# A change to a kernel

A Trainium2 kernel in Tile for eight cores. Each change is traced through the code before it is run; then its result is given, and at the end why.

## The reference

~~~python
import numpy as np
import jax
import jax.numpy as jnp
def _softmax(x, axis=-1):
    return jax.nn.softmax(x, axis=axis)
def _gelu(x):
    return jax.nn.gelu(x, approximate=True)
def _silu(x):
    return jax.nn.silu(x)
def _sigmoid(x):
    return jax.nn.sigmoid(x)
def _layernorm(x, axis=-1, eps=1e-05):
    m = jnp.mean(x, axis=axis, keepdims=True)
    v = jnp.var(x, axis=axis, keepdims=True)
    return (x - m) / jnp.sqrt(v + eps)
def _scatter_add(tgt, idx, src, axis=0):
    return tgt.at[idx].add(src)
def _segment_sum(src, seg, n):
    return jax.ops.segment_sum(src, seg, n)
kernel_name = 'mk_recurrent_d1_jaxref_r2_8f5a67'
def setup_float32(seed: int=0):
    np.random.seed(seed)
    _w = jnp.asarray
    def _L0_attn_setup():
        import jax, jax.numpy as jnp
        import numpy as np
        from jax import lax
        B, S, H = (8, 2048, 512)
        key = jax.random.key(0)
        ks = jax.random.split(key, 9)
        x = jax.random.normal(ks[0], (B, S, H), dtype=jnp.float32)
        time_decay = jax.random.normal(ks[1], (H,), dtype=jnp.float32) * 0.01
        time_mix_k = jnp.ones((H,), dtype=jnp.float32) * 0.5
        time_mix_v = jnp.ones((H,), dtype=jnp.float32) * 0.5
        time_mix_r = jnp.ones((H,), dtype=jnp.float32) * 0.5
        sc = 1.0 / np.sqrt(H)
        Wk = jax.random.uniform(ks[2], (H, H), jnp.float32, -sc, sc)
        Wv = jax.random.uniform(ks[3], (H, H), jnp.float32, -sc, sc)
        Wr = jax.random.uniform(ks[4], (H, H), jnp.float32, -sc, sc)
        Wo = jax.random.uniform(ks[5], (H, H), jnp.float32, -sc, sc)
        return {'x': x, 'time_decay': time_decay, 'time_mix_k': time_mix_k, 'time_mix_v': time_mix_v, 'time_mix_r': time_mix_r, 'Wk': Wk, 'Wv': Wv, 'Wr': Wr, 'Wo': Wo}
    _L0_attn_in = _L0_attn_setup()
    def _L0_ffn_setup():
        import jax, jax.numpy as jnp
        import numpy as np
        INT8_MAX = 127.0
        def _absmax_scale(x, axes):
            amax = jnp.max(jnp.abs(x), axis=axes, keepdims=True)
            return jnp.maximum(amax, 1e-12) / INT8_MAX
        key = jax.random.key(0)
        k1, k2 = jax.random.split(key)
        lhs = jax.random.normal(k1, (4, 4096, 512), dtype=jnp.float32)
        rhs = jax.random.normal(k2, (512, 512), dtype=jnp.float32)
        return {'lhs': lhs, 'rhs': rhs}
    _L0_ffn_in = _L0_ffn_setup()
    _d = {'L0_attn_x': _L0_attn_in['x'], 'L0_attn_time_decay': _L0_attn_in['time_decay'], 'L0_attn_time_mix_k': _L0_attn_in['time_mix_k'], 'L0_attn_time_mix_v': _L0_attn_in['time_mix_v'], 'L0_attn_time_mix_r': _L0_attn_in['time_mix_r'], 'L0_attn_Wk': _L0_attn_in['Wk'], 'L0_attn_Wv': _L0_attn_in['Wv'], 'L0_attn_Wr': _L0_attn_in['Wr'], 'L0_attn_Wo': _L0_attn_in['Wo'], 'L0_ffn_rhs': _L0_ffn_in['rhs']}
    _x0 = _d['L0_attn_x']
    _d['L0_attn_x'] = jax.random.normal(jax.random.fold_in(jax.random.key(0), 1), (8, 2048, 512), dtype=_x0.dtype)
    del _x0
    return _d
def reference_float32(L0_attn_x, L0_attn_time_decay, L0_attn_time_mix_k, L0_attn_time_mix_v, L0_attn_time_mix_r, L0_attn_Wk, L0_attn_Wv, L0_attn_Wr, L0_attn_Wo, L0_ffn_rhs):
    def _L0_attn_ref(x, time_decay, time_mix_k, time_mix_v, time_mix_r, Wk, Wv, Wr, Wo):
        import jax, jax.numpy as jnp
        import numpy as np
        from jax import lax
        B, S, H = (8, 2048, 512)
        d = jnp.exp(-jnp.exp(time_decay))
        b, s, h = x.shape
        def step(state, xt):
            new_state = xt + state * d
            return (new_state, state)
        init = jnp.zeros((b, h), dtype=x.dtype)
        _, prev = lax.scan(step, init, jnp.swapaxes(x, 0, 1))
        prev = jnp.swapaxes(prev, 0, 1)
        k_in = x * time_mix_k + prev * (1.0 - time_mix_k)
        v_in = x * time_mix_v + prev * (1.0 - time_mix_v)
        r_in = x * time_mix_r + prev * (1.0 - time_mix_r)
        _k = jnp.einsum('bsh,oh->bso', k_in, Wk)
        v = jnp.einsum('bsh,oh->bso', v_in, Wv)
        r = jax.nn.sigmoid(jnp.einsum('bsh,oh->bso', r_in, Wr))
        out = r * jnp.einsum('bsh,oh->bso', v, Wo)
        return out
    def _L0_ffn_ref(lhs, rhs):
        import jax, jax.numpy as jnp
        import numpy as np
        INT8_MAX = 127.0
        def _absmax_scale(x, axes):
            amax = jnp.max(jnp.abs(x), axis=axes, keepdims=True)
            return jnp.maximum(amax, 1e-12) / INT8_MAX
        lhs_scale = _absmax_scale(lhs, (2,))
        rhs_scale = _absmax_scale(rhs, (0,))
        q_lhs = jnp.clip(jnp.round(lhs / lhs_scale), -INT8_MAX, INT8_MAX).astype(jnp.int8)
        q_rhs = jnp.clip(jnp.round(rhs / rhs_scale), -INT8_MAX, INT8_MAX).astype(jnp.int8)
        acc = jax.lax.dot_general(q_lhs, q_rhs, (((2,), (0,)), ((), ())), preferred_element_type=jnp.int32)
        return acc.astype(jnp.float32) * lhs_scale * rhs_scale
    x = L0_attn_x
    xn = _layernorm(x, axis=-1)
    s = _L0_attn_ref(xn, L0_attn_time_decay, L0_attn_time_mix_k, L0_attn_time_mix_v, L0_attn_time_mix_r, L0_attn_Wk, L0_attn_Wv, L0_attn_Wr, L0_attn_Wo)
    g = _silu(_L0_ffn_ref(xn, L0_ffn_rhs))
    x = x + s * g
    return x
_drawn_inputs = setup_float32
def setup_float32(seed=0):
    import zlib
    import numpy as np
    out = dict(_drawn_inputs(seed))
    spreads = {'L0_attn_time_mix_k': (0.5, 0.2),
     'L0_attn_time_mix_v': (0.5, 0.2),
     'L0_attn_time_mix_r': (0.5, 0.2)}
    factors = {'L0_attn_time_decay': 8.0}
    for name, (base, spread) in spreads.items():
        noise = np.random.default_rng([zlib.crc32(name.encode()), seed]).standard_normal(out[name].shape)
        drawn = base * np.exp(spread * noise) if base else spread * noise
        out[name] = jnp.asarray(drawn.astype(out[name].dtype))
    for name, factor in factors.items():
        out[name] = (out[name] * factor).astype(out[name].dtype)
    return out
def setup_inputs():
    return {k: jnp.asarray(v).astype(jnp.bfloat16) for k, v in setup_float32(0).items()}
def reference(**inputs):
    out = reference_float32(**{k: v.astype(jnp.float32) for k, v in inputs.items()})
    return jax.tree.map(lambda v: v.astype(jnp.bfloat16), out)
~~~

## The kernel

This version passes the check below.

~~~python
from concourse import mybir
import concourse.bass as bass
from concourse.masks import make_identity
from concourse.libnrt import PhysicalAddress
from concourse.replica_groups import get_dma_mask_from_physical, logical_to_physical_core_id
A = mybir.AluOpType
AF = mybir.ActivationFunctionType
AX = mybir.AxisListType
BF, F16, F32 = mybir.dt.bfloat16, mybir.dt.float16, mybir.dt.float32
ET = mybir.EngineType
POOL, SP = ET.Pool, ET.SP
MAGIC = 1536.0
EPS = 2.0 ** -20
GROUPS = [(0, 1)] + [(t, 2) for t in range(1, 13, 2)] + [(13, 1), (14, 1), (15, 1)]
NGR = len(GROUPS)
def input_shard_spec():
    every = ("core_a", "core_b", "hbm")
    return {"L0_attn_x": (every, None, None), "L0_attn_Wr": (every, None), "L0_attn_Wo": (every, None), "L0_ffn_rhs": (None, every)}
def kernel(tc, ins, outs):
    with tc.manual_schedule(engines={ET.PE, ET.DVE, ET.Activation, ET.Pool, ET.SP}):
        body(tc, ins, outs)
def body(tc, ins, outs):
    nc = tc.nc
    V, S, G, T = nc.vector, nc.scalar, nc.gpsimd, nc.tensor
    out = outs[0]
    x_d = ins["L0_attn_x"]
    with tc.sbuf_pool(name="const", bufs=1) as cp, tc.sbuf_pool(name="xp", bufs=1) as xp, \
            tc.sbuf_pool(name="wk", bufs=2) as wk, \
            tc.psum_pool(name="pt", bufs=2) as pt, tc.psum_pool(name="pm", bufs=2) as pm, \
            tc.psum_pool(name="pa", bufs=2) as pa:
        wp = cp
        vec = cp.tile([12, 128], BF, name="vec")
        xs = xp.tile([128, 16, 512], BF, name="xs")
        def load_vec(eng, i, nm):
            eng.dma_start(out=vec[4 * i:4 * i + 4, :], in_=ins[nm][:].rearrange("(b p) -> b p", p=128))
        def load_x(a, b, eng=nc.sync):
            eng.dma_start(out=xs[:, a:b, :], in_=x_d[0, a * 128:b * 128, :].rearrange("(t p) c -> p t c", p=128))
        wv = wp.tile([128, 4, 512], BF, name="wv")
        wo = wp.tile([64, 512], BF, name="wo")
        wr = wp.tile([64, 512], BF, name="wr")
        rh = wp.tile([128, 4, 64], BF, name="rh")
        load_x(0, 1)
        load_vec(S, 2, "L0_attn_time_mix_r")
        load_vec(nc.sync, 1, "L0_attn_time_mix_v")
        load_vec(S, 0, "L0_attn_time_decay")
        nc.sync.dma_start(out=rh[:], in_=ins["L0_ffn_rhs"][:, :].rearrange("(b p) c -> p b c", p=128))
        S.dma_start(out=wr[:], in_=ins["L0_attn_Wr"][:, :])
        nc.sync.dma_start(out=wo[:], in_=ins["L0_attn_Wo"][:, :])
        load_x(1, 3)
        nc.sync.dma_start(out=wv[:], in_=ins["L0_attn_Wv"][:, :].rearrange("(b p) c -> p b c", p=128))
        load_x(3, 5)
        idh = cp.tile([128, 128], F16, name="idh")
        make_identity(nc, idh[:])
        idb = cp.tile([128, 128], BF, name="idb")
        V.tensor_copy(idb[:], idh[:])
        magic = cp.tile([128, 1], F32, name="magic")
        V.memset(magic[:], MAGIC)
        mhalf = cp.tile([128, 2], F32, name="mhalf")
        V.memset(mhalf[:], -0.5)
        zero = wp.tile([128, 512], BF, name="zero")
        V.memset(zero[:], 0.0)
        junk = cp.tile([128, 1], F32, name="junk")
        def warm(n):
            ps = pt.tile([128, 512], F32, name="ps", tag="tq", bufs=1)
            for _ in range(n):
                T.matmul(ps[:], lhsT=zero[:, :128], rhs=zero[:], start=True, stop=True)
        dec = cp.tile([128, 4], F32, name="dec")
        e1 = cp.tile([128, 4], F32, name="e1")
        tm = cp.tile([128, 8], F32, name="tm")
        sm = cp.tile([128, 8], F32, name="sm")
        ta = cp.tile([128, 8], F32, name="ta")
        ti = cp.tile([128, 8], F32, name="ti")
        rho = cp.tile([128, 8], F32, name="rho")
        dcs = [cp.tile([128, 4, 2], F16, name=f"dc{i}") for i in range(2)]
        for dc in dcs:
            G.memset(dc[:], 0.0)
        tah = cp.tile([128, 4], F32, name="tah")
        pv = pt.tile([128, 12], BF, name="pv", tag="tp", bufs=1)
        def cols_t():
            T.transpose(pv[:], vec[:], idb[:12, :12])
            S.activation(e1[:], pv[:, 0:4], AF.Exp)
            S.activation(dec[:], e1[:], AF.Exp, scale=-1.0)
            V.tensor_copy(tm[:], pv[:, 4:12])
        def cols_a():
            G.tensor_tensor(sm[:], tm[:], tm[:], op=A.mult)
            G.tensor_scalar(sm[:], sm[:], EPS * EPS, 2.0 * EPS, op0=A.is_lt, op1=A.mult)
            G.tensor_tensor(ta[:], tm[:], sm[:], op=A.add)
            G.tensor_scalar(tah[:], ta[:, 0:4], 0.5, 0.0, op0=A.mult, op1=A.add)
        def cols_b():
            G.tensor_scalar(rho[:], tm[:], -1.0, 1.0, op0=A.mult, op1=A.add)
            G.tensor_tensor(rho[:], rho[:], ti[:], op=A.mult)
            G.tensor_tensor(rho[:, 0:4], rho[:, 0:4], dec[:], op=A.subtract)
            G.tensor_tensor(rho[:, 4:8], rho[:, 4:8], dec[:], op=A.subtract)
        D = [dict() for _ in range(NGR)]
        def bn_stats(g):
            t0, n = GROUPS[g]
            D[g]["bs"] = [wk.tile([128, 6], F32, name="bs", bufs=4) for _ in range(n)]
            for t in range(n):
                V.bn_stats(D[g]["bs"][t][:], xs[:, t0 + t, :])
        def bn_aggr(g):
            mv = D[g]["mv"] = wk.tile([128, 2, 2], F32, name="mv", bufs=3)
            for t in range(GROUPS[g][1]):
                V.bn_aggr(mv[:, t, :], D[g]["bs"][t][:])
        def bn(g):
            bn_stats(g)
            bn_aggr(g)
        def pow_rstd(g):
            n = GROUPS[g][1]
            d = D[g]
            ve = wk.tile([128, 2], F32, name="ve")
            G.tensor_scalar(ve[:, :n], d["mv"][:, :n, 1], 1.0, 1e-5, op0=A.mult, op1=A.add)
            d["rstd"] = wk.tile([128, 2], F32, name="rstd")
            G.tensor_tensor(d["rstd"][:, :n], ve[:, :n], mhalf[:, :n], op=A.pow)
        def norm(g, eng):
            t0, n = GROUPS[g]
            d = D[g]
            mv = d["mv"]
            if "rstd" not in d:
                pow_rstd(g)
            rstd = d["rstd"]
            xn = d["xn"] = wk.tile([128, 2, 512], F16, name="xn", bufs=3)
            if eng is V:
                for t in range(n):
                    V.tensor_scalar(xn[:, t, :], xs[:, t0 + t, :], mv[:, t, 0:1], rstd[:, t:t + 1], op0=A.subtract, op1=A.mult)
                return
            nm = wk.tile([128, 2], F32, name="nm")
            G.tensor_scalar(nm[:, :n], mv[:, :n, 0], -1.0, 0.0, op0=A.mult, op1=A.add)
            for t in range(n):
                G.tensor_scalar(xn[:, t, :], xs[:, t0 + t, :], nm[:, t:t + 1], rstd[:, t:t + 1], op0=A.add, op1=A.mult)
        def amax(g, between=(lambda: None, lambda: None)):
            n = GROUPS[g][1]
            d = D[g]
            am = wk.tile([128, 2], F32, name="am")
            V.tensor_reduce(am[:, :n], d["xn"][:, :n, :], axis=AX.X, op=A.max, apply_absolute_value=True)
            between[0]()
            ls = d["ls"] = wk.tile([128, 2], F32, name="ls", bufs=4)
            V.tensor_scalar(ls[:, :n], am[:, :n], 1e-12, 1.0 / 127.0, op0=A.max, op1=A.mult)
            between[1]()
            c = d["c"] = wk.tile([128, 2], F32, name="c")
            V.reciprocal(c[:, :n], ls[:, :n])
        def quant(g):
            n = GROUPS[g][1]
            d = D[g]
            q = d["q"] = wk.tile([128, 2, 512], F16, name="q")
            for t in range(n):
                S.activation(q[:, t, :], d["xn"][:, t, :], AF.Identity, bias=magic[:], scale=d["c"][:, t:t + 1])
        def tr(g, src, hbs, ps):
            n = GROUPS[g][1]
            for hb in hbs:
                for t in range(n):
                    T.transpose(ps[:, hb, t * 128:(t + 1) * 128], D[g][src][:, t, hb * 128:(hb + 1) * 128], idh[:])
        def tx(g):
            d = D[g]
            d["tx"] = pt.tile([128, 4, 256], F16, name="ps", tag="tp", bufs=1)
            tr(g, "xn", range(4), d["tx"])
        def scan_init(g):
            d = D[g]
            d["st"] = wk.tile([128, 4, 258], F16, name="st", bufs=3)
            d["vi"] = wk.tile([128, 4, 256], BF, name="vi")
            d["ri"] = wk.tile([128, 4, 256], BF, name="ri")
        def carry(g):
            if g == 0:
                V.memset(D[g]["st"][:, :, 1:2], 0.0)
            else:
                last = D[g - 1]["st"][:, :, 1 + GROUPS[g - 1][1] * 128]
                G.tensor_tensor(dcs[g % 2][:, :, 0], last, dec[:], op=A.mult)
                G.tensor_copy(D[g]["st"][:, :, 1], last)
        def carry_in(g):
            if g:
                tx = D[g]["tx"][:, :, 0:2]
                V.tensor_tensor(tx, tx, dcs[g % 2][:], op=A.add)
        def scan(g, hb):
            d = D[g]
            N = GROUPS[g][1] * 128
            V.tensor_tensor_scan(d["st"][:, hb, 2:2 + N], dec[:, hb:hb + 1].to_broadcast([128, N]), d["tx"][:, hb, :N], 0.0, op0=A.mult, op1=A.add)
        def premix(g, nm, hb, eng):
            d = D[g]
            N = GROUPS[g][1] * 128
            k = {"vi": 0, "ri": 4}[nm]
            o, i, sc = d[nm][:, hb, :N], d["st"][:, hb, 1:1 + N], rho[:, k + hb:k + hb + 1]
            if eng is S:
                S.activation(o, i, AF.Copy, scale=sc)
            else:
                eng.tensor_scalar(o, i, sc, 1.0, op0=A.mult, op1=A.mult)
        def mix(g, nm, eng=V):
            d = D[g]
            N = GROUPS[g][1] * 128
            eng.tensor_tensor(d[nm][:, :, :N], d[nm][:, :, :N], d["st"][:, :, 2:2 + N], op=A.add)
        def tq(g):
            N = GROUPS[g][1] * 128
            d = D[g]
            d["qt"] = wk.tile([128, 4, 256], F16, name="qt")
            ps = pt.tile([128, 4, 256], F16, name="ps", tag="tq", bufs=1)
            tr(g, "q", range(4), ps)
            S.activation(d["qt"][:, :, :N], ps[:, :, :N], AF.Copy, bias=-MAGIC)
        piece = {k: wp.tile([128, 256], BF, name=f"p{k}") for k in "rgq"}
        full = {k: cp.tile([128, 8, 256], BF, name=f"f{k}") for k in "rgq"}
        Wt = {k: full[k][:].rearrange("p r (h o) -> p h r o", h=4) for k in "rgq"}
        ra = wp.tile([64, 1], F32, name="ra")
        rc = wp.tile([64, 1], F32, name="rc")
        rsc = wp.tile([64, 1], F32, name="rsc")
        rq = wp.tile([64, 512], F16, name="rq")
        rd = wp.tile([64, 512], BF, name="rd")
        woT = wp.tile([128, 4, 64], BF, name="woT")
        P = {}
        def blk(k):
            return piece[k][:].rearrange("p (h o) -> p h o", h=4)
        def to_cols(nm, src, pool):
            ps = P[nm] = pool.tile([128, 4, 64], BF, name="mm")
            for hb in range(4):
                T.transpose(ps[:, hb, :], src[:, hb * 128:(hb + 1) * 128], idb[:64, :64])
        def rhs_t():
            ps = P["rh"] = pa.tile([64, 512], BF, name="mm")
            for hb in range(4):
                T.transpose(ps[:, hb * 128:(hb + 1) * 128], rh[:, hb, :], idb[:])
        def bcast(col):
            return col.unsqueeze(2).to_broadcast([128, 4, 64])
        def gmm():
            ps = P["g"] = pm.tile([128, 4, 64], F32, name="mm")
            for hb in range(4):
                for jb in range(4):
                    T.matmul(ps[:, hb, :], lhsT=wv[:, jb, hb * 128:(hb + 1) * 128], rhs=woT[:, jb, :], start=(jb == 0), stop=(jb == 3))
        def mm(g, src, w):
            n = GROUPS[g][1]
            if src == "qt":
                ps = D[g]["acc"] = [pa.tile([128, 512], F32, name="mm") for _ in range(n)]
                outs_ = [p[:] for p in ps]
            else:
                ps = D[g]["mm", src] = pm.tile([128, 2, 512], F32, name="mm")
                outs_ = [ps[:, t, :] for t in range(n)]
            for t in range(n):
                for hb in range(4):
                    T.matmul(outs_[t], lhsT=D[g][src][:, hb, t * 128:(t + 1) * 128], rhs=Wt[w][:, hb], start=(hb == 0), stop=(hb == 3))
        def silu(g):
            d = D[g]
            d["gg"] = []
            for t in range(GROUPS[g][1]):
                gg = wk.tile([128, 512], BF, name="gg", bufs=4)
                d["gg"].append(gg)
                S.activation(gg[:], d["acc"][t][:], AF.Silu, scale=d["ls"][:, t:t + 1])
        def tanh(g):
            d = D[g]
            n = GROUPS[g][1]
            th = d["th"] = wk.tile([128, 2, 512], BF, name="th")
            S.activation(th[:, :n, :], d["mm", "ri"][:, :n, :], AF.Tanh, scale=0.5)
        def epi1(g):
            d = D[g]
            n = GROUPS[g][1]
            t1 = d["t1"] = wk.tile([128, 2, 512], BF, name="t1")
            V.scalar_tensor_tensor(t1[:, :n, :], d["th"][:, :n, :], 1.0, d["mm", "vi"][:, :n, :], op0=A.add, op1=A.mult)
        def epi2(g):
            d = D[g]
            d["u"] = []
            for t in range(GROUPS[g][1]):
                u = wk.tile([128, 512], BF, name="u", bufs=6)
                d["u"].append(u)
                V.tensor_tensor(u[:], d["t1"][:, t, :], d["gg"][t][:], op=A.mult)
        def resid(g, eng):
            t0, n = GROUPS[g]
            o = D[g]["o"] = wk.tile([128, 2, 512], BF, name="o", bufs=3)
            for t in range(n):
                eng.tensor_tensor(o[:, t, :], D[g]["u"][t][:], xs[:, t0 + t, :], op=A.add)
        land = [cp.tile([128, 7, 512], BF, name=f"l{t}") for t in range(16)]
        with tc.collective(replica_groups=[list(range(8))], shared_outs=[t[:] for t in land] + [full[k][:] for k in "rgq"], sems=19) as cc:
            def share(k):
                sem = cc.sems[16 + "rgq".index(k)]
                cc.remote_dma_broadcast_einops(full[k][:], piece[k][:], remote_sem=sem, repeat="R p f -> S p R f")
            def shared(k):
                cc.wait_inc(cc.sems[16 + "rgq".index(k)], 16, acquire=[full[k][:]])
            warm(4)
            bn(0)
            cols_t()
            pow_rstd(0)
            cols_a()
            rhs_t()
            to_cols("r", wr, pm)
            norm(0, V)
            V.tensor_tensor(blk("r"), P["r"][:], bcast(ta[:, 4:8]), op=A.mult)
            V.reciprocal(ti[:], ta[:])
            cols_b()
            share("r")
            tx(0)
            to_cols("o", wo, pa)
            S.copy(woT[:], P["o"][:])
            V.tensor_reduce(ra[:], P["rh"][:], axis=AX.X, op=A.max, apply_absolute_value=True)
            scan_init(0)
            carry(0)
            steps = [lambda: V.tensor_scalar(rsc[:], ra[:], 1e-12, 1.0 / 127.0, op0=A.max, op1=A.mult), lambda: V.reciprocal(rc[:], rsc[:]), lambda: None, lambda: None]
            for hb in range(4):
                scan(0, hb)
                premix(0, "ri", hb, S)
                steps[hb]()
                if hb == 1:
                    S.activation(rq[:], P["rh"][:], AF.Identity, bias=magic[:64], scale=rc[:])
            warm(6)
            V.tensor_scalar(rd[:], rq[:], -MAGIC, rsc[:], op0=A.add, op1=A.mult)
            to_cols("q", rd, pa)
            S.copy(blk("q"), P["q"][:])
            share("q")
            S.activation(junk[:], magic[:], AF.Silu)
            for hb in range(4):
                premix(0, "vi", hb, S)
            load_x(5, 9, S)
            load_x(9, 16, S)
            bn(1)
            pow_rstd(1)
            gmm()
            V.tensor_tensor(blk("g"), P["g"][:], bcast(tah[:]), op=A.mult)
            share("g")
            mix(0, "ri")
            shared("r")
            mm(0, "ri", "r")
            mix(0, "vi")
            norm(1, V)
            amax(0)
            scan_init(1)
            carry(1)
            shared("g")
            def slot(s, fin):
                n1, n2 = s + 1 < NGR, s + 2 < NGR
                if n1:
                    tx(s + 1)
                if s:
                    silu(s - 1)
                quant(s)
                if n2:
                    bn_stats(s + 2)
                if n1:
                    carry_in(s + 1)
                if n2:
                    bn_aggr(s + 2)
                    norm(s + 2, G)
                if n1:
                    for hb in range(2):
                        scan(s + 1, hb)
                        premix(s + 1, "ri", hb, S)
                if s:
                    epi2(s - 1)
                    fin(s - 1)
                    mm(s, "ri", "r")
                tq(s)
                if n1:
                    for hb in range(2, 4):
                        scan(s + 1, hb)
                        premix(s + 1, "ri", hb, S)
                    if n2:
                        scan_init(s + 2)
                        carry(s + 2)
                tanh(s)
                mm(s, "vi", "g")
                if n1:
                    for hb in range(4):
                        premix(s + 1, "vi", hb, S if hb < 2 else G)
                    mix(s + 1, "vi", G)
                    if s:
                        amax(s + 1, (lambda: mix(s + 1, "ri"), lambda: epi1(s)))
                    else:
                        mix(1, "ri")
                        amax(1, (lambda: epi1(0), lambda: None))
                else:
                    epi1(s)
                if not s:
                    shared("q")
                mm(s, "qt", "q")
            def send(k):
                t0, n = GROUPS[k]
                u = D[k]["u"]
                last = k >= NGR - 3
                if last:
                    resid(k, V)
                for arm in tc.SwitchCoreId([POOL, SP], n=128):
                    rank = arm.logical % 8
                    base = arm.logical - rank
                    phys = [logical_to_physical_core_id(base + r, arm.node_id_4) for r in range(8)]
                    dst = PhysicalAddress.from_phys(phys[0] % 128, node_id=arm.node_id_4)
                    masks = {r: get_dma_mask_from_physical(phys[r], phys[0]) for r in range(1, 8)}
                    rows = slice(t0 * 128, (t0 + n) * 128)
                    if rank:
                        for i in range(n):
                            t = t0 + i
                            cc.remote_dma_fused([bass.RemoteDMATransfer(
                                srcs=[u[i][:], xs[:, t, :]], alu_op=1, dma_engine_mask=masks[rank],
                                dsts=[bass.Dst(land[t][:, rank - 1, :], rid=dst.rid, pnc=dst.pnc, write_sem=cc.sems[t].sem)])])
                    else:
                        if k == 0:
                            cc.wait_entry_barrier(synchronizes=[])
                        if not last:
                            resid(k, G)
                        own = lambda: nc.sync.dma_start(out=out[0, rows, :].rearrange("(t p) c -> p t c", p=128), in_=D[k]["o"][:, :n, :])
                        if last:
                            own()
                        for t in range(t0, t0 + n):
                            cc.wait_inc(cc.sems[t], sum(m.bit_count() for m in masks.values()), acquire=[land[t][:]])
                            nc.sync.dma_start(out=out[1:8, t * 128:(t + 1) * 128, :].rearrange("r p c -> p r c"), in_=land[t][:])
                        if not last:
                            own()
            for s in range(NGR):
                slot(s, send)
            silu(NGR - 1)
            epi2(NGR - 1)
            send(NGR - 1)
~~~

## The check

Each version is built for the chip and then run in the instruction-level simulator with its race detector on. The run must end, and the outputs must be finite and agree with the reference within bounds. A version can fail by a data race, a semaphore race, a deadlock, NaN or inf, wrong values, a read of memory that it has not written, or a refusal by the build. The simulator fills memory that was never written with NaN and refuses most reads of bytes that still belong to an earlier tile. Tile gives a tile its slot at its first write; tiles of one tag take their slots in the order in which the code first writes them, while other ready work may be reordered; a deadlock over slots is found when the kernel is built.

## Change 1, to the kernel above

~~~diff
--- before.py
+++ after.py
@@ -36,18 +36,18 @@
         def load_x(a, b, eng=nc.sync):
             eng.dma_start(out=xs[:, a:b, :], in_=x_d[0, a * 128:b * 128, :].rearrange("(t p) c -> p t c", p=128))
         wv = wp.tile([128, 4, 512], BF, name="wv")
-        wo = wp.tile([64, 512], BF, name="wo")
-        wr = wp.tile([64, 512], BF, name="wr")
+        wo = wk.tile([128, 512], BF, name="wo", tag="u", bufs=6)[:64]
+        wr = wk.tile([128, 512], BF, name="wr", tag="u", bufs=6)[:64]
         rh = wp.tile([128, 4, 64], BF, name="rh")
         load_x(0, 1)
-        load_vec(S, 2, "L0_attn_time_mix_r")
+        load_vec(nc.sync, 2, "L0_attn_time_mix_r")
         load_vec(nc.sync, 1, "L0_attn_time_mix_v")
-        load_vec(S, 0, "L0_attn_time_decay")
+        load_vec(nc.sync, 0, "L0_attn_time_decay")
         nc.sync.dma_start(out=rh[:], in_=ins["L0_ffn_rhs"][:, :].rearrange("(b p) c -> p b c", p=128))
-        S.dma_start(out=wr[:], in_=ins["L0_attn_Wr"][:, :])
-        nc.sync.dma_start(out=wo[:], in_=ins["L0_attn_Wo"][:, :])
+        nc.sync.dma_start(out=wr, in_=ins["L0_attn_Wr"][:, :])
+        nc.sync.dma_start(out=wo, in_=ins["L0_attn_Wo"][:, :])
+        nc.sync.dma_start(out=wv[:], in_=ins["L0_attn_Wv"][:, :].rearrange("(b p) c -> p b c", p=128))
         load_x(1, 3)
-        nc.sync.dma_start(out=wv[:], in_=ins["L0_attn_Wv"][:, :].rearrange("(b p) c -> p b c", p=128))
         load_x(3, 5)
         idh = cp.tile([128, 128], F16, name="idh")
         make_identity(nc, idh[:])
@@ -76,21 +76,20 @@
             G.memset(dc[:], 0.0)
         tah = cp.tile([128, 4], F32, name="tah")
         pv = pt.tile([128, 12], BF, name="pv", tag="tp", bufs=1)
-        def cols_t():
+        def cols():
             T.transpose(pv[:], vec[:], idb[:12, :12])
+            V.tensor_copy(tm[:], pv[:, 4:12])
             S.activation(e1[:], pv[:, 0:4], AF.Exp)
             S.activation(dec[:], e1[:], AF.Exp, scale=-1.0)
-            V.tensor_copy(tm[:], pv[:, 4:12])
-        def cols_a():
-            G.tensor_tensor(sm[:], tm[:], tm[:], op=A.mult)
-            G.tensor_scalar(sm[:], sm[:], EPS * EPS, 2.0 * EPS, op0=A.is_lt, op1=A.mult)
-            G.tensor_tensor(ta[:], tm[:], sm[:], op=A.add)
-            G.tensor_scalar(tah[:], ta[:, 0:4], 0.5, 0.0, op0=A.mult, op1=A.add)
-        def cols_b():
-            G.tensor_scalar(rho[:], tm[:], -1.0, 1.0, op0=A.mult, op1=A.add)
-            G.tensor_tensor(rho[:], rho[:], ti[:], op=A.mult)
-            G.tensor_tensor(rho[:, 0:4], rho[:, 0:4], dec[:], op=A.subtract)
-            G.tensor_tensor(rho[:, 4:8], rho[:, 4:8], dec[:], op=A.subtract)
+            V.tensor_tensor(sm[:], tm[:], tm[:], op=A.mult)
+            V.tensor_scalar(sm[:], sm[:], EPS * EPS, 2.0 * EPS, op0=A.is_lt, op1=A.mult)
+            V.tensor_tensor(ta[:], tm[:], sm[:], op=A.add)
+            V.reciprocal(ti[:], ta[:])
+            V.tensor_scalar(rho[:], tm[:], -1.0, 1.0, op0=A.mult, op1=A.add)
+            V.tensor_tensor(rho[:], rho[:], ti[:], op=A.mult)
+            V.tensor_scalar(tah[:], ta[:, 0:4], 0.5, 0.0, op0=A.mult, op1=A.add)
+            V.tensor_tensor(rho[:, 0:4], rho[:, 0:4], dec[:], op=A.subtract)
+            V.tensor_tensor(rho[:, 4:8], rho[:, 4:8], dec[:], op=A.subtract)
         D = [dict() for _ in range(NGR)]
         def bn_stats(g):
             t0, n = GROUPS[g]
@@ -199,8 +198,8 @@
         ra = wp.tile([64, 1], F32, name="ra")
         rc = wp.tile([64, 1], F32, name="rc")
         rsc = wp.tile([64, 1], F32, name="rsc")
-        rq = wp.tile([64, 512], F16, name="rq")
-        rd = wp.tile([64, 512], BF, name="rd")
+        rq = wk.tile([128, 512], F16, name="rq", tag="u", bufs=6)[:64]
+        rd = wk.tile([128, 512], BF, name="rd", tag="u", bufs=6)[:64]
         woT = wp.tile([128, 4, 64], BF, name="woT")
         P = {}
         def blk(k):
@@ -213,8 +212,9 @@
             ps = P["rh"] = pa.tile([64, 512], BF, name="mm")
             for hb in range(4):
                 T.transpose(ps[:, hb * 128:(hb + 1) * 128], rh[:, hb, :], idb[:])
-        def bcast(col):
-            return col.unsqueeze(2).to_broadcast([128, 4, 64])
+        def evac(k, col):
+            for hb in range(4):
+                S.activation(blk(k)[:, hb, :], P[k][:, hb, :], AF.Copy, scale=col[:, hb:hb + 1])
         def gmm():
             ps = P["g"] = pm.tile([128, 4, 64], F32, name="mm")
             for hb in range(4):
@@ -241,7 +241,7 @@
         def tanh(g):
             d = D[g]
             n = GROUPS[g][1]
-            th = d["th"] = wk.tile([128, 2, 512], BF, name="th")
+            th = d["th"] = wk.tile([128, 2, 512], BF, name="th", bufs=1)
             S.activation(th[:, :n, :], d["mm", "ri"][:, :n, :], AF.Tanh, scale=0.5)
         def epi1(g):
             d = D[g]
@@ -252,76 +252,101 @@
             d = D[g]
             d["u"] = []
             for t in range(GROUPS[g][1]):
-                u = wk.tile([128, 512], BF, name="u", bufs=6)
+                u = wk.tile([128, 512], BF, name="u", tag="u", bufs=6)
                 d["u"].append(u)
                 V.tensor_tensor(u[:], d["t1"][:, t, :], d["gg"][t][:], op=A.mult)
         def resid(g, eng):
             t0, n = GROUPS[g]
-            o = D[g]["o"] = wk.tile([128, 2, 512], BF, name="o", bufs=3)
+            o = D[g]["o"] = wk.tile([128, 2, 512], BF, name="o", bufs=2)
             for t in range(n):
                 eng.tensor_tensor(o[:, t, :], D[g]["u"][t][:], xs[:, t0 + t, :], op=A.add)
-        land = [cp.tile([128, 7, 512], BF, name=f"l{t}") for t in range(16)]
+        folded = {t0 + i for t0, n in GROUPS[:4] for i in range(n)}
+        land = [cp.tile([128, 8 if t in folded else 7, 512], BF, name=f"l{t}") for t in range(16)]
         with tc.collective(replica_groups=[list(range(8))], shared_outs=[t[:] for t in land] + [full[k][:] for k in "rgq"], sems=19) as cc:
             def share(k):
                 sem = cc.sems[16 + "rgq".index(k)]
                 cc.remote_dma_broadcast_einops(full[k][:], piece[k][:], remote_sem=sem, repeat="R p f -> S p R f")
             def shared(k):
                 cc.wait_inc(cc.sems[16 + "rgq".index(k)], 16, acquire=[full[k][:]])
+            S.activation(junk[:], magic[:], AF.Exp)
             warm(4)
             bn(0)
-            cols_t()
+            cols()
             pow_rstd(0)
-            cols_a()
             rhs_t()
             to_cols("r", wr, pm)
             norm(0, V)
-            V.tensor_tensor(blk("r"), P["r"][:], bcast(ta[:, 4:8]), op=A.mult)
-            V.reciprocal(ti[:], ta[:])
-            cols_b()
+            V.tensor_reduce(ra[:], P["rh"][:], axis=AX.X, op=A.max, apply_absolute_value=True)
+            evac("r", ta[:, 4:8])
             share("r")
             tx(0)
             to_cols("o", wo, pa)
             S.copy(woT[:], P["o"][:])
-            V.tensor_reduce(ra[:], P["rh"][:], axis=AX.X, op=A.max, apply_absolute_value=True)
             scan_init(0)
             carry(0)
-            steps = [lambda: V.tensor_scalar(rsc[:], ra[:], 1e-12, 1.0 / 127.0, op0=A.max, op1=A.mult), lambda: V.reciprocal(rc[:], rsc[:]), lambda: None, lambda: None]
-            for hb in range(4):
+            V.tensor_scalar(rsc[:], ra[:], 1e-12, 1.0 / 127.0, op0=A.max, op1=A.mult)
+            scan(0, 0)
+            V.reciprocal(rc[:], rsc[:])
+            S.activation(rq, P["rh"][:], AF.Identity, bias=magic[:64], scale=rc[:])
+            for hb in range(1, 4):
                 scan(0, hb)
+            for hb in range(4):
                 premix(0, "ri", hb, S)
-                steps[hb]()
-                if hb == 1:
-                    S.activation(rq[:], P["rh"][:], AF.Identity, bias=magic[:64], scale=rc[:])
-            warm(6)
-            V.tensor_scalar(rd[:], rq[:], -MAGIC, rsc[:], op0=A.add, op1=A.mult)
+                premix(0, "vi", hb, G)
+            warm(3)
+            gmm()
+            V.tensor_scalar(rd, rq, -MAGIC, rsc[:], op0=A.add, op1=A.mult)
             to_cols("q", rd, pa)
             S.copy(blk("q"), P["q"][:])
             share("q")
+            evac("g", tah)
+            share("g")
             S.activation(junk[:], magic[:], AF.Silu)
-            for hb in range(4):
-                premix(0, "vi", hb, S)
+            bn(1)
+            pow_rstd(1)
+            mix(0, "ri")
+            mix(0, "vi", G)
+            warm(6)
+            shared("r")
+            mm(0, "ri", "r")
+            amax(0)
+            norm(1, V)
+            scan_init(1)
+            carry(1)
+            tx(1)
+            quant(0)
             load_x(5, 9, S)
             load_x(9, 16, S)
-            bn(1)
-            pow_rstd(1)
-            gmm()
-            V.tensor_tensor(blk("g"), P["g"][:], bcast(tah[:]), op=A.mult)
-            share("g")
-            mix(0, "ri")
-            shared("r")
-            mm(0, "ri", "r")
-            mix(0, "vi")
-            norm(1, V)
-            amax(0)
-            scan_init(1)
-            carry(1)
+            bn(2)
+            norm(2, G)
+            carry_in(1)
+            for hb in range(4):
+                scan(1, hb)
+                premix(1, "ri", hb, V)
+            scan_init(2)
+            carry(2)
+            tq(0)
             shared("g")
+            mm(0, "vi", "g")
+            tanh(0)
+            for hb in range(4):
+                premix(1, "vi", hb, S)
+            mix(1, "ri")
+            mix(1, "vi", G)
+            amax(1, (lambda: epi1(0), lambda: None))
+            shared("q")
+            mm(0, "qt", "q")
+            silu(0)
+            warm(3)
             def slot(s, fin):
                 n1, n2 = s + 1 < NGR, s + 2 < NGR
                 if n1:
                     tx(s + 1)
-                if s:
+                if s > 1:
                     silu(s - 1)
+                else:
+                    epi2(0)
+                    fin(0)
                 quant(s)
                 if n2:
                     bn_stats(s + 2)
@@ -334,10 +359,10 @@
                     for hb in range(2):
                         scan(s + 1, hb)
                         premix(s + 1, "ri", hb, S)
-                if s:
+                if s > 1:
                     epi2(s - 1)
                     fin(s - 1)
-                    mm(s, "ri", "r")
+                mm(s, "ri", "r")
                 tq(s)
                 if n1:
                     for hb in range(2, 4):
@@ -352,15 +377,9 @@
                     for hb in range(4):
                         premix(s + 1, "vi", hb, S if hb < 2 else G)
                     mix(s + 1, "vi", G)
-                    if s:
-                        amax(s + 1, (lambda: mix(s + 1, "ri"), lambda: epi1(s)))
-                    else:
-                        mix(1, "ri")
-                        amax(1, (lambda: epi1(0), lambda: None))
+                    amax(s + 1, (lambda: mix(s + 1, "ri"), lambda: epi1(s)))
                 else:
                     epi1(s)
-                if not s:
-                    shared("q")
                 mm(s, "qt", "q")
             def send(k):
                 t0, n = GROUPS[k]
@@ -373,28 +392,26 @@
                     base = arm.logical - rank
                     phys = [logical_to_physical_core_id(base + r, arm.node_id_4) for r in range(8)]
                     dst = PhysicalAddress.from_phys(phys[0] % 128, node_id=arm.node_id_4)
-                    masks = {r: get_dma_mask_from_physical(phys[r], phys[0]) for r in range(1, 8)}
-                    rows = slice(t0 * 128, (t0 + n) * 128)
-                    if rank:
+                    masks = [get_dma_mask_from_physical(phys[r], phys[0]) for r in range(8)]
+                    fold = t0 in folded
+                    r0 = 0 if fold else 1
+                    if rank >= r0:
                         for i in range(n):
                             t = t0 + i
                             cc.remote_dma_fused([bass.RemoteDMATransfer(
                                 srcs=[u[i][:], xs[:, t, :]], alu_op=1, dma_engine_mask=masks[rank],
-                                dsts=[bass.Dst(land[t][:, rank - 1, :], rid=dst.rid, pnc=dst.pnc, write_sem=cc.sems[t].sem)])])
-                    else:
+                                dsts=[bass.Dst(land[t][:, rank - r0, :], rid=dst.rid, pnc=dst.pnc, write_sem=cc.sems[t].sem)])])
+                    if rank == 0:
                         if k == 0:
                             cc.wait_entry_barrier(synchronizes=[])
-                        if not last:
+                        if not last and not fold:
                             resid(k, G)
-                        own = lambda: nc.sync.dma_start(out=out[0, rows, :].rearrange("(t p) c -> p t c", p=128), in_=D[k]["o"][:, :n, :])
-                        if last:
-                            own()
                         for t in range(t0, t0 + n):
-                            cc.wait_inc(cc.sems[t], sum(m.bit_count() for m in masks.values()), acquire=[land[t][:]])
-                            nc.sync.dma_start(out=out[1:8, t * 128:(t + 1) * 128, :].rearrange("r p c -> p r c"), in_=land[t][:])
-                        if not last:
-                            own()
-            for s in range(NGR):
+                            cc.wait_inc(cc.sems[t], sum(m.bit_count() for m in masks[r0:]), acquire=[land[t][:]])
+                            nc.sync.dma_start(out=out[r0:8, t * 128:(t + 1) * 128, :].rearrange("r p c -> p r c"), in_=land[t][:])
+                        if not fold:
+                            nc.sync.dma_start(out=out[0, t0 * 128:(t0 + n) * 128, :].rearrange("(t p) c -> p t c", p=128), in_=D[k]["o"][:, :n, :])
+            for s in range(1, NGR):
                 slot(s, send)
             silu(NGR - 1)
             epi2(NGR - 1)
~~~

### Trace

1. The diff, hunk by hunk.
   - Loads: `wo`, `wr` move to `wk`, tag "u" (6 slots), as `[:64]` views. Small loads go on `nc.sync`, and `wv` loads before `load_x(1, 3)`.
   - `cols`: GpSimd column arithmetic moves to VectorE (`sm`, `ta`, `rho`, `tah`).
   - `rq`, `rd` also move to tag "u".
   - `evac` replaces `bcast` multiplies with four ScalarE copies for "r" and "g".
   - `th` goes from 2 slots to 1, `o` from 3 to 2. `folded` makes seven `land` tiles 8 deep.
   - Preamble: group 0's slot is written out, and `gmm`, `share`, `shared`, `warm` and the loads are reordered.
   - `slot`: starts at 1, with `epi2(0)`/`fin(0)` at its head for s=1.
   - `send`: rank 0 sends to itself for folded groups, `masks` becomes a list, and `own` follows the waits.

2. Space. `folded` comes from `GROUPS[:4]` = (0,1),(1,2),(3,2),(5,2), so tiles 0 to 6. Seven tiles grow by 512 bf16 = 1024 B, +7168 B. `wo`, `wr`, `rq`, `rd` each leave `cp`: -4096 B. One `th` slot is 2·512·2 = 2048 B, and one `o` slot the same: -4096 B. The "u" tag stays at 6 slots of 1024 B. Net -1024 B. No PSUM pool changes size.

3. Tag "u". First writes in code order: `wr`, `wo` (DMA), `rq` (ScalarE), `rd` (VectorE), `u` of group 0, then two of group 1. The first six take the six slots, and the seventh (second `u` of group 1) takes `wr`'s. Does a live reader remain? `wr` is last read by `to_cols("r", wr, pm)` in the preamble, long before `epi2(1)` in slot 2. Group 2's tiles take `wo` and `rq`, whose readers, `to_cols("o", ...)` and the `rd` op, are also past. Are the views usable? They are written whole (`out=wr`, `rq`, `rd`) over partitions 0–63; `wr`, `wo` and `rd` are read as `src[:, hb * 128:...]` with `idb[:64, :64]`, and `rq` whole by the `rd` op. No reader touches partitions 64–127, which stay unwritten.

4. `cols`. `tm` is copied from `pv[:, 4:12]` before `sm`, `ta`, `ti`, `rho` and `tah`. `dec` comes from two ScalarE Exps queued before the `rho` subtractions need it. VectorE's operands are fp32 SBUF with 8 or 4 columns, except `pv`, its one PSUM input. `ti` = 1/`ta`, and `rho` = (1-tm)·ti - dec, as before. Could G wait backwards on VectorE? `pow_rstd(0)` needs only `bn(0)` and `mhalf`, both earlier on VectorE. `norm(0, V)` follows. No cycle.

5. `evac("r", ta[:, 4:8])`: column hb of the slice is ta column 4+hb, the r columns. `evac("g", tah)` takes the 0.5·ta v columns. Each is a Copy with a per-partition scale, PSUM to SBUF bf16, legal for ScalarE. Four writes cover hb 0..3 of `piece`, so `share` reads written bytes. The extra Exp on `junk` reads `magic`, already memset; `junk` is never read.

6. Reordered preamble, PSUM slots. `pm` order: r, g, ri0, vi0, with two slots. ri0 waits for `evac("r")`, vi0 for `evac("g")`. Could TensorE block on an `evac("g")` that itself waits on TensorE? `evac("g")` follows `S.copy(blk("q"), ...)`, which waits for `to_cols("q", rd, pa)`; TensorE queues gmm, then to_cols q, both before `mm(0, "vi", "g")`. Closed. `pa` order: rh, o, q, acc0. Through `rd`, q waits for the `rq` activation, the last reader of rh; ScalarE issues that after `rc`, which VectorE issues after `scan(0, 0)`. By then both rh and o are released, so acc0 finds a free slot. Tag "tp": pv, tx0, tx1, and tx1 waits for the four `scan(0, hb)`. Tag "tq": the warm tiles have no reader, and tq0 follows.

7. Preamble engine queues. ScalarE: the junk Exp, the two Exps of `cols`, evac r, woT, rq, premix ri ×4, copy q, evac g, Silu, quant 0, two loads, tq copy, tanh 0, premix vi ×4, silu 0. `quant(0)` needs `amax(0)`, on VectorE after `rd`, `bn(1)`, `mix(0, "ri")`: `rd` and the mix are fed by earlier ScalarE work, `bn(1)` by a load on `nc.sync`. GpSimd: premix(0, "vi") waits for scans; the shares wait for copy q and evac g; `pow_rstd(1)` follows, needing `bn(1)`. VectorE's `norm(1, V)` waits for that, and nothing the shares need lies behind it. `bn(2)` reads xs 3 and 4, from `load_x(3, 5)`. `bn_stats(3)` in slot 1 reads 5 and 6, from `load_x(5, 9, S)`, issued in the preamble. No cycle.

8. Is group 0's slot complete, and is anything done twice? The preamble has tx 1, quant 0, bn 2, norm 2, carry_in 1, scan 1 with premix ri, scan_init/carry 2, tq 0, mm vi 0, tanh 0, premix and mix 1, amax 1 with epi1 0, mm qt 0, silu 0. Slot 1 then does tx 2, epi2 0, fin 0, quant 1, bn 3, carry_in 2, scan 2, mm ri 1. `carry(1)` uses `dcs[1]`, `carry(2)` uses `dcs[0]`, each before its `carry_in`. In slot 1 the later `if s > 1` skips a second `epi2(0)`. Slot 2 does `silu(1)`, epi2 1, send 1. Slot 9 does epi2 8 and send 8; the tail does 9. Each group once. `shared("r")`, `shared("g")`, `shared("q")` each precede the first `mm` reading that `full` tile.

9. `th` with one slot: tanh(s+1) on ScalarE waits for epi1(s) on VectorE, which needs mm vi(s), queued on TensorE before anything of slot s+1. For s=0, epi1(0) waits for `shared("g")`, whose eight sends depend on no later work. Progress holds.

10. `send`, folded groups. For k=0, `r0`=0: every rank writes `land[t][:, rank, :]`, indices 0..7 of depth 8, and the store covers `out[0:8]` with 8. For k=4, t0=7 is not in `folded`: ranks 1..7 write 0..6 of depth 7, and out 1:8 matches. Rank 0's row 0 is then stored from `o`, written by `resid(k, G)` (k=4..6) or V (k=7..9). For k below 4 `resid` is skipped and `o` is not read.

11. Semaphore counts. The wait is `sum(m.bit_count() for m in masks[r0:])`, and each sender uses `masks[rank]`. With r0=0 that includes the self mask. Is a self mask defined? The helper's body is left out. `shared` waits for 16 while a broadcast with "S" over eight destinations includes the sender itself, so sends to one's own core are already in use; 16 over eight is two each. Each `cc.sems[t]` serves one tile and one wait, so no other increment can meet it. The data of all eight writers is covered by the sum and by `acquire=[land[t][:]]` before the store.

12. Rank 0's self send precedes `wait_entry_barrier`. Does it write before peers are ready? It writes only its own `land`, and `share` has already sent remotely from the same core. The barrier still stands ahead of `cc.wait_inc`. How the builder checks that order is not printed.

13. `o` with two slots and `own` after the waits. On core 0, resid(9, V) needs the store of group 7, which SP issues after the waits on tile 13. Those need the other ranks' send 7, which depends on nothing from core 0 after the shares. resid(6, G) likewise waits for own 4. A finite wait, not a cycle. On other ranks `o` has no reader.

14. Weighing. Arithmetic, slots and counts agree, and no queue cycle appears. The riskiest new access is rank 0's write into its own `land[t][:, 0, :]`, closed by `masks[r0:]` in the wait ahead of the store. Residual doubt is the unseen self mask and the self send ahead of the entry barrier. The forecast is a pass.

Verdict before the run: it passes the check (chance of passing: 77 in 100).

### Result

The version produced NaN or inf.

~~~text
concourse.bass_interp.WorkerFailure: Worker process crashed during simulation: 1 (exit code 1), 2 (exit code 1), 3 (exit code 1), 4 (exit code 1), 5 (exit code 1), 6 (exit code 1), 7 (exit code 1), 8 (exit code 1)
Worker 1 raised bass_rust.NonfiniteError: dt.float32@magic_137_set:[[1, 128], [1, 1]]_acted has 128 nonfinite elements, 100%
(The other workers' errors are in this exception's `raised`, and on stderr.)
~~~

## Trying a fix

The message names a float32 operand `magic_137_set` with pattern [[1, 128], [1, 1]], that is 128 partitions of one element, and says that its "acted" form has 128 nonfinite elements, 100%. That fits an activation whose input is `magic`, filled with MAGIC = 1536.0. The change adds `S.activation(junk[:], magic[:], AF.Exp)` before `warm(4)`. exp(1536) is far above the fp32 maximum, about 3.4e38 or exp(88.7), so every partition gives inf. That nothing reads `junk` does not help: the result itself is tested. Step 5 checked only that `magic` is written and `junk` never read. A repair can keep the early Exp and give it a finite result. `mhalf` is fp32, already memset to -0.5, and exp(-0.5) is about 0.61. The other junk activation, Silu of 1536, is finite and stays.

~~~diff
--- before.py
+++ after.py
@@ -269,5 +269,5 @@
             def shared(k):
                 cc.wait_inc(cc.sems[16 + "rgq".index(k)], 16, acquire=[full[k][:]])
-            S.activation(junk[:], magic[:], AF.Exp)
+            S.activation(junk[:], mhalf[:, 0:1], AF.Exp)
             warm(4)
             bn(0)
~~~

The Exp now reads one written column of `mhalf` and yields about 0.61 on all 128 partitions, so this inf cannot recur. VectorE fills `mhalf` early and waits for nothing on ScalarE, so no cycle is added, and no tile or count changes. The first fault stopped the run near its start, so later work is untested. What remains is mainly rank 0's send to itself: its mask, its count and its place before the entry barrier. Chance of passing: 80 in 100.

The patched version was refused by the build.

~~~text
(TensorTensor: I-367)Source Kernel "test_kernel:timed_kernel"File "kernel.py",line 170 [INTERNAL_ERROR] [NCC_IXCG864] ISA check failed - Please open a support ticket at https:/issues/new. You may also be able to obtain more information using the 'XLA_IR_DEBUG' and 'XLA_HLO_DEBUG' environment variables.
~~~

### A second try, on top of the first

The first cause was right: no nonfinite value is reported, and the build now refuses a TensorTensor, I-367, for an ISA check. By the diff's line numbers, line 170 is `V.tensor_tensor(tx, tx, dcs[g % 2][:], op=A.add)` in `carry_in`. It writes F16 into the PSUM tile `tx`; the Trainium skill, under "PSUM — Partial Sum Buffer", allows VectorE only 4-byte dtypes there. That this is the failed check is likely, not shown: the message names no rule, and the same line stood in the passing version. The diff newly calls it from the preamble; what that altered is not printed. The repair must carry dec·last without this write. The scan forms dec·initial + tx[0], so `last` as fp32 initial value is that carry, for every group. No other elementwise line writes PSUM.

~~~diff
--- before.py
+++ after.py
@@ -72,7 +72,5 @@
         ti = cp.tile([128, 8], F32, name="ti")
         rho = cp.tile([128, 8], F32, name="rho")
-        dcs = [cp.tile([128, 4, 2], F16, name=f"dc{i}") for i in range(2)]
-        for dc in dcs:
-            G.memset(dc[:], 0.0)
+        dcs = [cp.tile([128, 4], F32, name=f"dc{i}") for i in range(2)]
         tah = cp.tile([128, 4], F32, name="tah")
         pv = pt.tile([128, 12], BF, name="pv", tag="tp", bufs=1)
@@ -163,14 +161,11 @@
             else:
                 last = D[g - 1]["st"][:, :, 1 + GROUPS[g - 1][1] * 128]
-                G.tensor_tensor(dcs[g % 2][:, :, 0], last, dec[:], op=A.mult)
+                G.tensor_copy(dcs[g % 2][:], last)
                 G.tensor_copy(D[g]["st"][:, :, 1], last)
-        def carry_in(g):
-            if g:
-                tx = D[g]["tx"][:, :, 0:2]
-                V.tensor_tensor(tx, tx, dcs[g % 2][:], op=A.add)
         def scan(g, hb):
             d = D[g]
             N = GROUPS[g][1] * 128
-            V.tensor_tensor_scan(d["st"][:, hb, 2:2 + N], dec[:, hb:hb + 1].to_broadcast([128, N]), d["tx"][:, hb, :N], 0.0, op0=A.mult, op1=A.add)
+            init = dcs[g % 2][:, hb:hb + 1] if g else 0.0
+            V.tensor_tensor_scan(d["st"][:, hb, 2:2 + N], dec[:, hb:hb + 1].to_broadcast([128, N]), d["tx"][:, hb, :N], init, op0=A.mult, op1=A.add)
         def premix(g, nm, hb, eng):
             d = D[g]
@@ -320,5 +315,4 @@
             bn(2)
             norm(2, G)
-            carry_in(1)
             for hb in range(4):
                 scan(1, hb)
@@ -351,6 +345,4 @@
                 if n2:
                     bn_stats(s + 2)
-                if n1:
-                    carry_in(s + 1)
                 if n2:
                     bn_aggr(s + 2)
~~~

The refused TensorTensor is gone, and its sum moves into the first step of each scan, with less rounding. `carry(g)` writes all four fp32 columns before `scan(g, hb)` reads them, and reuse two groups later comes after those scans. Each `dcs` tile still takes 16 bytes. The risks are the scan's pointer form, which no printed line uses, and a refusal whose true reason lies elsewhere, since the unchanged line built before. Rank 0's self send may also still fail. Chance of passing: 60 in 100.

The patched version passed the check.

The run confirms both patches together: no nonfinite value and no refusal is left, and the scan takes an fp32 pointer as its initial value (the patched version was not run on a chip). The Exp patch cures the inf. The refusal after the first patch did not show this, although the second try took it so: a version that the build refuses need not have been simulated, and only the last run shows that the inf is gone. The carry patch gives up `carry_in` and GpSimd's product with `dec`. It was not tried apart, and its reason rests on unprinted build rules. Of "for every group": group 0 keeps 0.0.

## Why change 1 failed

The rule that decides the first fault comes from the run: a nonfinite result of an activation stops the simulator, even in a tile that nothing reads. Before the change the only activation on `magic` alone was Silu, which stays finite, and the Exp calls read only `pv` and `e1`.

The build's refusal is a second matter, and its rule is not established. The Trainium skill, under "PSUM — Partial Sum Buffer", has VectorE write 4-byte dtypes to PSUM, and `carry_in` wrote F16 there. But the same line on the same kind of tile built before the change, so that rule alone does not explain why it was refused only now. Change 1 itself reached the simulator with that line and with its call in the preamble, and the first patch altered only the operand of the Exp. The last run shows that the kernel builds once the line is gone and the carry enters through the scan's initial value.

On a chip the inf would sit in a tile that no instruction reads, so only the checker objects.

The trace in hindsight. Step 5 went wrong: "The extra Exp on `junk` reads `magic`, already memset; `junk` is never read." It checked that the input was written and the output unread, but never put the number into the function. The added line and `MAGIC = 1536.0` were both printed, and the check as described refuses NaN or inf.

Step 14 therefore ranked rank 0's write into its own `land` as the riskiest access and missed a certain failure near the start. The patched version keeps that self send and passes, its mask, its count and its place before the `wait_entry_barrier` call included.

Step 12 is right that the barrier precedes `cc.wait_inc` in the code, but that call executes nothing by default: core 0's later accesses to `land[t]` wait, so the store waits for the count. The step 11 conclusion survives, because `acquire=[land[t][:]]` covers that store.

The build's refusal could not be read off the trace's material: the line that it names was in the passing kernel unchanged.

To carry over. When an activation is added, even a dummy one whose result nothing reads, evaluate its function at the values it is given: a nonfinite result stops the simulator all the same.
